# A change to a kernel

A Trainium2 kernel in Tile. Each change is traced through the code before it is run; then its result is given, and at the end why.

## The inputs

From the reference program:

~~~python
kernel_name = 'mk_seq_preln_d1_jaxref_r4_021d00'
~~~

The reference program's inputs, by name, type and shape:

~~~text
L0_attn_x: float32 [4, 2048, 256]
L0_attn_w_qkv: float32 [768, 256]
L0_attn_b_qkv: float32 [768]
L0_attn_w_o: float32 [256, 256]
L0_attn_b_o: float32 [256]
L0_ffn_w_gate: float32 [8, 256]
L0_ffn_w1: float32 [8, 256, 128]
L0_ffn_w2: float32 [8, 128, 256]
L0_ffn_w3: float32 [8, 256, 128]
L0_ffn_sw1: float32 [256, 256]
L0_ffn_sw2: float32 [256, 256]
L0_ffn_sw3: float32 [256, 256]
L0_ffn_expert_bias: float32 [8]
~~~

## The kernel

This version passes the check below. Parts that the changes do not touch are left out, as marked.

~~~python
from contextlib import ExitStack
from collections import deque
from heapq import heapify, heapreplace
from math import exp
from random import Random
import numpy as np
import concourse.bass as bass
import concourse.tile as tile
from concourse import mybir
F32 = mybir.dt.float32
F32R = mybir.dt.float32r
BF16 = mybir.dt.bfloat16
AF = mybir.ActivationFunctionType
ALU = mybir.AluOpType
AX = mybir.AxisListType
PSUM = bass.MemoryType.PSUM
DRAM = bass.MemoryType.DRAM
P = 128
D = 256
H = 16
C = 16
E = 8
HID = 128
QC = 512
TQ = QC // P
VW = 4 * (C + 1) + 15
EPS = 1e-5
SCALE = 1.0 / 16.0
BIG = 3e38
LEAD0 = 3
LEAD = 6
HORIZON = 46
COMMIT = 10
LATE = 0.01, 0.1, 16
TURNS = 60
NET = 6
BANKS = 7
class Plan:
    class Engine:
        def __init__(self, real, book):
            self.real, self.book = real, book
        def __getattr__(self, name):
            f = getattr(self.real, name)
            def call(*a, **k):
                r = f(*a, **k)
                aps = [x for x in list(a) + list(k.values()) if hasattr(x, "tensor")]
                self.book(name, aps[0], aps[1:], k)
                return r
            return call
    def __init__(self):
        self.clock = dict.fromkeys(("PE", "DVE", "ACT", "POOL", "SP"), 0.0)
        self.ready, self.read, self.before = {}, {}, {}
        self.rings = {}
        self.mode, self.drained, self.group, self.fresh = None, 0.0, [0.0, 0.0], [True, True]
    def wrap(self, key, real):
        return Plan.Engine(real, getattr(self, "book_" + key.lower()))
    def level(self):
        t = max(self.clock.values())
        self.clock = dict.fromkeys(self.clock, t)
        self.group = [t, t]
        for d in self.ready, self.read:
            for k in d:
                d[k] = min(d[k], t)
    def when(self, *tiles):
        return max([self.ready.get(x.tensor.name, 0.0) for x in tiles], default=0.0)
    def opened(self, ring, n, t):
        r = self.rings.setdefault(ring, [])
        if len(r) >= n:
            self.before[t.tensor.name] = r[-n]
        r.append(t.tensor.name)
        return t
    def free(self, ring, n):
        r = self.rings.get(ring, [])
        return self.read.get(r[-n], float("inf")) if len(r) >= n else 0.0
    def waits(self, out, ins, lat):
        w = max([self.ready.get(x.tensor.name, 0.0) + lat for x in ins], default=0.0)
        before = self.before.pop(out.tensor.name, None)
        return w if before is None else max(w, self.read.get(before, 0.0) + 55)
    def run(self, key, out, ins, ns, w, end):
        name = out.tensor.name
        t = max(self.clock[key], w)
        self.clock[key] = t + ns
        for x in ins:
            self.read[x.tensor.name] = max(self.read.get(x.tensor.name, 0.0), t + ns + end)
        self.ready[name] = max(self.ready.get(name, 0.0), t + ns + end)
        return t
# ... lines 87 to 119 left out
    def book_dve(self, name, out, ins, k):
        self.run("DVE", out, ins, 66 + 1.04 * max(x.free_size() for x in [out] + ins), self.waits(out, ins, 40), 85)
    def book_act(self, name, out, ins, k):
        self.run("ACT", out, ins, 20 + 0.875 * out.free_size() + 130 * (len(ins) - 1), self.waits(out, ins, 105), 105)
    def book_pool(self, name, out, ins, k):
        self.run("POOL", out, ins, 180 + 2.1 * out.free_size() + (800 if k or out.free_size() < 8 else 0), self.waits(out, ins, 60), 60)
    def book_sp(self, name, out, ins, k):
        self.run("SP", out, ins, 60, self.waits(out, ins, 100), 2300 + out.size() / 40)
class Ahead:
    def __init__(self):
        self.random = Random(1).random
    def run(self, seq, i, state):
        (pe, g0, g1, drained, f0, f1, mode, dve, act, ban, exps, free, nm, ns, na, no, vfree, ip, idd, late) = state
# ... lines 133 to 268 left out
        def again():
            nonlocal state
            k = 0
            while k < len(later):
                if self.run(later[k:k + 1], 0, state) is not None:
                    state = self.end
                    out.append(later.pop(k))
                    k = 0
                else:
                    k += 1
# ... lines 279 to 292 left out
        def mark(i):
            del marks[i + 1:]
            for k in range(i * step, n - step, step):
                self.run(seq[k:k + step], 0, marks[-1])
                marks.append(self.end)
# ... lines 298 to 300 left out
        for _ in range(turns):
# ... lines 302 to 325 left out
    cols, at, parts = {}, 0, []
    def put(name, a):
        nonlocal at
        a = np.broadcast_to(np.asarray(a, np.float32), (P, np.shape(a)[-1]))
        cols[name] = (at, at + a.shape[1])
        parts.append(a)
        at += a.shape[1]
# ... lines 333 to 347 left out
def pad_array(L):
    pad = np.zeros((32, L), np.float32)
    pad[15] = 1.0
    return pad
def body(tc, B, L, cols, x, wqkv, bqk, wst, bst, bv, wo, bo, wg, w1, w2, w3, sw1, sw2, sw3, ebias, cst, pad, out):
    nc = tc.nc
    plan = Plan()
    V, S, G, T = (plan.wrap(*x) for x in (("DVE", nc.vector), ("ACT", nc.scalar), ("POOL", nc.gpsimd), ("PE", nc.tensor)))
    Q = plan.wrap("SP", nc.sync)
    nchunk = B * L // QC
    NT = B * L // P
    NK = L // P
    NKC = L // QC
    NPER = L // QC
    MXS = 2 * 4 * 2 * NKC // NK
    ctx = ExitStack()
    pool = lambda name, bufs=1, space=None: ctx.enter_context(
        tc.tile_pool(name=name, bufs=bufs, **({"space": space} if space else {})))
    cp = pool("const")
    sb = pool("sb")
    ps_av = pool("ps_av", 1, PSUM)
    first_m = tc.tile_pool(name="first_m", bufs=3, space=PSUM)
    ps_m, ps_b = first_m.__enter__(), None
    dr = pool("dr", 1, DRAM)
    r2 = lambda a: a.rearrange("p a b -> p (a b)")
    def need(kind, ns=0, *tiles, more=0, act=940):
        return kind, ns, tiles, more, act
    def gate(open_):
        return "g", open_, (), 0, 0
    def mtile(name):
        if ps_b is None:
            return plan.opened("m", 3, ps_m.tile([P, 512], F32, tag="m", name=name))
        k = min(range(BANKS), key=lambda k: (plan.free(f"b{k}", 1), k))
        return plan.opened(f"b{k}", 1, ps_b.tile([P, 512], F32, tag=f"b{k}", name=name))
    stile = mtile
    def rows(t, c):
        return t[c * QC:(c + 1) * QC, :].rearrange("(t p) d -> p t d", p=P)
    f4s, f4_dead = [], {""}
    def f4(name, dt=F32):
        f4s.append(name)
        return sb.tile([P, 2, QC], dt, tag="f4", name=name, bufs=3)
    def f4_free(n):
        return all(x in f4_dead for x in ([""] * 3 + f4s)[-3:][:n])
    def hl(name, tag="hp", bufs=2):
        return [sb.tile([P, 2, QC], F32R, tag=tag, name=f"{name}{q}", bufs=bufs) for q in "hl"]
    xin = {}
    def load_x(ch, **kw):
        xin[ch] = sb.tile([P, TQ, D], F32, name=f"x_{ch}", **(kw or dict(tag="x", bufs=2)))
        Q.dma_start(xin[ch], rows(x, ch))
    load_x(0)
    cs = cp.tile([P, cst.shape[1]], F32, tag="cs", name="cs")
    K = {n: cs[:, a:b] for n, (a, b) in cols.items()}
    ident = K["ident"]
    def load_w(src, tag, bufs):
        tmp = sb.tile([P, 2, src.shape[1]], F32, tag=tag, name="wt", bufs=bufs)
        Q.dma_start(tmp, src.rearrange("(t p) n -> p t n", p=P))
        return tmp
    def split(name, tmp, out=None, eng=None):
        h, l = out or [cp.tile([P, 2, tmp.shape[2]], F32R, tag=f"{name}{q}", name=f"{name}{q}") for q in "hl"]
        S.copy(h, tmp)
        (eng or V).tensor_tensor(l, tmp, h.bitcast(F32), ALU.subtract)
        return h, l
    def small(name, src, shape):
        t = cp.tile(shape, F32, tag=name, name=name)
        Q.dma_start(t, src)
        return t
# ... lines 414 to 423 left out
    wob = sb.tile([P, 2, QC], F32, tag="et", name="wob", bufs=6)
# ... lines 425 to 427 left out
    def mm3(o, lhs, rhs, lsl, rsl):
        k = 0
        for t in range(2):
            for a, b in ((0, 0), (0, 1), (1, 0)):
                T.matmul(o, lhs[a][:, t, lsl], rhs[b][:, t, rsl], start=k == 0, stop=k == 5)
                k += 1
    def mm3g(o, lhs, rhs, lsl, rsl):
        k = 0
        for t in range(2):
            for a, b in ((0, 0), (0, 1), (1, 0)):
                T.matmul(o, lhs[a][:, t, lsl], rhs[b][:, t, rsl], start=k == 0, stop=k == 5)
                k += 1
            if t == 0:
                yield need("c2", 705)
    kst = [cp.tile([P, 2, L], F32R, tag=f"kst{i}", name=f"kst{i}") for i in range(2)]
    qst = [cp.tile([P, 2, QC], F32R, tag=f"qst{i}", name=f"qst{i}") for i in range(3)]
    kd = [dr.tile([H, 64, L], F32, tag=f"kd{i}", name=f"kd{i}") for i in range(B)]
    qd = [dr.tile([H, 64, L], F32, tag=f"qd{i}", name=f"qd{i}") for i in range(B)]
    vd = [dr.tile([P, 4, NK, VW], F32, tag=f"vd{i}", name=f"vd{i}") for i in range(B)]
    ad = [dr.tile([H, 32, L], F32, tag=f"ad{i}", name=f"ad{i}") for i in range(B)]
    resd = dr.tile([B * L, D], F32, tag="resd", name="resd")
    nhalf = cp.tile([P, TQ], F32, tag="nhalf", name="nhalf")
    V.memset(nhalf, -0.5)
    def fill_rows(t, r0, h0, h1, tok=slice(0, L)):
        src = pad[r0:r0 + 16, tok]
        Q.dma_start(t[h0:h1, 48:64, tok], src.unsqueeze(0).broadcast_to([h1 - h0, 16, src.shape[1]]))
    def layernorm(X, Y, name):
        st = sb.tile([P, TQ, 6], F32, tag="bnst", name=f"st_{name}", bufs=2)
        mv = sb.tile([P, TQ, 2], F32, tag="bnmv", name=f"mv_{name}", bufs=2)
        rs = sb.tile([P, 2, TQ], F32, tag="bnrs", name=f"rs_{name}", bufs=2)
# ... lines 458 to 470 left out
    def to_channels(src, name, keep=None, fast=False, out=None):
        h, l = out or hl(f"t_{name}")
        if not fast:
            for c in range(2):
                f = keep[:, c, :] if keep is not None else sb.tile([P, QC], F32, tag="qkf", name=f"f_{name}{c}", bufs=2)
                pt = stile(f"pt_{name}{c}")
                for i in range(TQ):
                    T.transpose(pt[:, i * P:(i + 1) * P], src[:, i, c * P:(c + 1) * P], ident)
                S.copy(f, pt)
                G.tensor_copy(h[:, c, :], f)
                G.tensor_tensor(l[:, c, :], f, h[:, c, :].bitcast(F32), ALU.subtract)
                if c == 0:
                    yield need("s1", 436, act=470)
            return h, l
        for c in range(2):
            pt = mtile(f"pt_{name}{c}")
            for i in range(TQ):
                T.transpose(pt[:, i * P:(i + 1) * P], src[:, i, c * P:(c + 1) * P], ident)
            S.copy(keep[:, c, :], pt)
            S.copy(h[:, c, :], pt)
            V.tensor_tensor(l[:, c, :], pt, h[:, c, :].bitcast(F32), ALU.subtract)
            yield
        return h, l
    mark = {}
    xTs = {}
    vts = [cp.tile([P, 4, 2, VW], F32, tag=f"vt{i}", name=f"vt{i}") for i in range(2)]
    for t in vts:
        G.memset(t, 1.0)
    def qk_proj(b, c, m, alloc=None):
# ... lines 500 to 511 left out
        hi = sb.tile([P, QC], F32R, tag="hi", name=f"hi_{n}", bufs=3)
        lo = sb.tile([P, QC], F32R, tag="lo", name=f"lo_{n}", bufs=3)
        f = sb.tile([P, QC], F32, tag="qkf", name=f"qkf_{n}", bufs=2)
        S.activation(f, pp, AF.Identity, bias=b_qk[:, m:m + 1])
        (S.copy if alloc else G.tensor_copy)(hi, f)
        mark["G"] = G.tensor_tensor(lo, f, hi.bitcast(F32), ALU.subtract).ins
# ... lines 518 to 521 left out
    def v_proj(b, c, half, alloc=None):
# ... lines 523 to 526 left out
        for j in range(2):
            i = 2 * half + j
            mm3(pv[:, j * D:(j + 1) * D], xT, w_v, slice(i * P, (i + 1) * P), slice(0, D))
            if not alloc and j == 0:
                yield need("c2", 705)
        if alloc:
            yield
        for j in range(2):
            S.copy(vt[:, :, j, 0:68].rearrange("p g (h c) -> p g h c", c=17)[:, :, :, 0:16],
                   pv[:, j * D:(j + 1) * D].rearrange("p (g h c) -> p g h c", g=4, c=16))
        k0 = c * TQ + 2 * half
        Q.dma_start(vd[b][:, :, k0:k0 + 2, :], vt)
    xls = {}
    def norm(b, c):
        n = f"{b}_{c}"
        xls[b, c] = sb.tile([P, TQ, D], F32, tag="xn" if b == 0 and c % 2 else "xl", name=f"xl_{n}", bufs=1)
        yield from layernorm(xin[b * NPER + c], xls[b, c], f"a{n}")
    def residual(b, c):
        ch = b * NPER + c
        X, xl = xin.pop(ch), xls[b, c]
        for i in range(TQ):
            G.tensor_tensor(X[:, i, :], X[:, i, :], xl[:, i, :], ALU.add)
            if i % 2:
                yield need("p", 1400)
        for i in range(TQ):
            G.tensor_tensor(X[:, i, :], X[:, i, :], b_o, ALU.add)
            if i % 2:
                yield need("p", 1400 if i == 1 else 0)
        Q.dma_start(rows(resd, ch), X)
    normed, turned_x, stored = set(), set((0, c) for c in range(NPER)), set((0, c) for c in range(NPER))
    def prev(b, c, n=1):
        k = b * NPER + c - n
        return k // NPER, k % NPER
    def qkv_first(b, c):
        yield gate(lambda: prev(b, c, 2) in stored)
        load_x(b * NPER + c)
        tok = slice(c * QC, (c + 1) * QC)
        fill_rows(kd[b], 0, 0, H, tok)
        fill_rows(qd[b], 16, 0, H, tok)
        yield gate(lambda: prev(b, c) in stored and prev(b, c) in turned_x)
        yield need("d", 420, xin[b * NPER + c], more=3)
        yield from norm(b, c)
        normed.add((b, c))
        sums.append(store(b, c))
    def store(b, c):
        yield need("p", 1400, xls[b, c])
        yield from residual(b, c)
        stored.add((b, c))
    def qkv(b, c):
        yield gate(lambda: (b, c) in normed)
        yield need("s1", 436, xls[b, c], more=1, act=470)
        xTs[b, c] = yield from to_channels(xls[b, c], f"x{b}_{c}", out=hl(f"t_x{b}_{c}", "hq"))
        turned_x.add((b, c))
        for k, m in enumerate((2, 3, 0, 1)):
            yield need("s2", 705, *xTs[b, c], more=5 - k, act=470 if k < 4 else 660)
            yield from qk_proj(b, c, m)
        for half in range(2):
            yield need("s2", 705, *xTs[b, c], more=1 - half, act=530)
            yield from v_proj(b, c, half)
        del xTs[b, c]
    oh = cp.tile([P, NT, 2, E], BF16, tag="oh", name="oh")
    wgt = cp.tile([P, NT, 2], F32, tag="wgt", name="wgt")
    RN = {b * NPER + c: f"{b}_{c}" for b in range(B) for c in range(NPER)}
    def route(ch, x2T):
        n = f"{ch}"
        r = lambda nm, shape, dt=F32: sb.tile(shape, dt, tag="r_" + nm, name=f"{nm}_{n}", bufs=1)
        yield need("m1", 300, x2T)
# ... lines 594 to 652 left out
    ah = cp.tile([P, 2, HID], F32R, tag="ah", name="ah")
    al = cp.tile([P, 2, HID], F32R, tag="al", name="al")
    abT = cp.tile([P, E, 8], F32, tag="abT", name="abT")
    acc8 = cp.tile([8, D], F32, tag="acc8", name="acc8")
    x8 = cp.tile([P, 2, 8], F32, tag="x8", name="x8")
    def tables():
        with tc.issue_after(mark["G"]):
            G.memset(ah.bitcast(F32), 0.0)
            G.memset(al.bitcast(F32), 0.0)
        aT = sb.tile([P, 2, E, 8], F32, tag="aT8", name="aT8", bufs=1)
        bT = sb.tile([P, E, 8], F32, tag="bT8", name="bT8", bufs=1)
        wes = {}
        def load(e):
            wes[e] = sb.tile([P, 2, 2, HID], F32, tag="x", name=f"we_{e}", bufs=2)
            for q in range(2):
                Q.dma_start(wes[e][:, q], (w1, w3)[q][e].rearrange("(t p) n -> p t n", p=P))
        load(0)
        for e in range(E):
            if e + 1 < E:
                load(e + 1)
            yield need("s1", 450, wes[e])
            pa = stile(f"ta{e}")
            for q in range(2):
                for t in range(2):
                    T.matmul(pa[:, 8 * q:8 * q + 8], wes[e][:, q, t, :], x8[:, t, :], start=t == 0, stop=t == 1)
            S.copy(aT[:, 0, e, :], pa[:, 0:8])
            S.copy(bT[:, e, :], pa[:, 8:16])
        yield need("p", 300, aT, bT)
        G.tensor_copy(aT[:, 1], aT[:, 0])
        G.tensor_tensor(abT, bT, aT[:, 0], ALU.mult)
        yield need("s1", 109, aT)
        pt = stile("tb")
        T.transpose(pt[:, 0:P], aT.rearrange("p d e j -> p (d e j)"), ident)
        for d in range(2):
            r0 = 64 * d
            S.copy(ah[r0:r0 + 64, d, :], pt[r0:r0 + 64, 0:P])
            V.tensor_tensor(al[r0:r0 + 64, d, :], pt[r0:r0 + 64, 0:P], ah[r0:r0 + 64, d, :].bitcast(F32), ALU.subtract)
        yield need("p")
    NR = 2 * NT
    NR0 = NR - 2 * TQ
    of = oh.rearrange("p t s e -> p (t s) e")
    wf = wgt.rearrange("p t s -> p (t s)")
    M = {}
    def moe_first():
        yield gate(lambda: not side)
        cs_ = sb.tile([P, 2, E], F32, tag="m_cs", name="m_cs", bufs=1)
        wsq = sb.tile([P, NR], F32, tag="m_wsq", name="m_wsq", bufs=1)
        oj = sb.tile([P, NR, E], F32, tag="xl", name="m_oj", bufs=1)
        M.update(cs=cs_, wsq=wsq, oj=oj)
        yield need("d", 2000)
        moe_rows(0, NR0, 0)
        yield need("p")
    def moe_rows(r0, r1, k):
        cs_, wsq, oj = M["cs"], M["wsq"], M["oj"]
        V.tensor_reduce(cs_[:, k, :], of[:, r0:r1, :].rearrange("p r e -> p e r"), AX.X, ALU.add)
        G.tensor_tensor(wsq[:, r0:r1], wf[:, r0:r1], wf[:, r0:r1], ALU.mult)
        G.tensor_tensor(oj[:, r0:r1, :], of[:, r0:r1, :], wsq[:, r0:r1].unsqueeze(2).broadcast_to([P, r1 - r0, E]), ALU.mult)
    def moe():
        moe_rows(NR0, NR, 1)
        cs_, oj = M["cs"], M["oj"]
        pc = mtile("m_pc")
        for k in range(2):
            T.matmul(pc[0:E, 0:P], cs_[:, k, :], K["ones"], start=k == 0, stop=k == 1)
        tot = sb.tile([E, P], F32, tag="mr", name="m_tot", bufs=2)
        V.tensor_copy(tot, pc[0:E, 0:P])
        cum = mtile("m_cum")
        T.matmul(cum[:, 0:E + 1], tot, K["below"][0:E, :], start=True, stop=True)
        ge = sb.tile([P, NR, E + 1], BF16, tag="vst", name="m_ge", bufs=2)
        oe = sb.tile([P, NR, E], BF16, tag="hq", name="m_oe", bufs=2)
        gb = sb.tile([P, E, 32], F32, tag="qkf", name="m_gb", bufs=2)
        G.memset(gb, 0.0)
        w_2 = []
        pg = ps_av.tile([P, QC], F32, tag="av", name="pg")
        GR = 8
        NG = NR // GR
        ows, oTs, ths = {}, {}, {}
        def ranges(r0, r1):
            n = r1 - r0
            V.tensor_tensor(ge[:, r0:r1], K["rows"][:, r0:r1].unsqueeze(2).broadcast_to([P, n, E + 1]),
                            cum[:, 0:E + 1].unsqueeze(1).broadcast_to([P, n, E + 1]), ALU.is_ge)
            V.tensor_tensor(oe[:, r0:r1], ge[:, r0:r1, 0:E], ge[:, r0:r1, 1:E + 1], ALU.subtract)
        def pick(g):
            sl = slice(g * GR, (g + 1) * GR)
            ob = sb.tile([P, GR, E, 8], BF16, tag="x", name=f"ob_{g}", bufs=2)
            ow = ows[g] = sb.tile([P, GR, E, 8], F32, tag="lo", name=f"ow_{g}", bufs=3)
            ee = oe[:, sl, :].unsqueeze(3).broadcast_to([P, GR, E, 8])
            V.tensor_tensor(ob, ee, of[:, sl, :].unsqueeze(2).broadcast_to([P, GR, E, 8]), ALU.mult)
            G.tensor_tensor(ow, ee, oj[:, sl, :].unsqueeze(2).broadcast_to([P, GR, E, 8]), ALU.mult)
            pt = mtile(f"mo_{g}")
            obf = ob.rearrange("p r e j -> p (r e j)")
            for q in range(GR // 2):
                T.matmul(pt[:, q * P:(q + 1) * P], obf[:, q * P:(q + 1) * P], identb, start=True, stop=True)
            oT = oTs[g] = sb.tile([P, GR // 2, P], F32R, tag="hi", name=f"oT_{g}", bufs=3)
            V.tensor_copy(r2(oT), pt)
        def hidden(g):
# ... lines 748 to 752 left out
            th = ths[g] = sb.tile([P, GR, HID], F32, tag="et", name=f"mth_{g}", bufs=6)
            r0 = g * GR
            for q in range(4):
                S.activation(th[:, q, :], pu[0][:, q * HID:(q + 1) * HID], AF.Sigmoid, scale=wf[:, r0 + q:r0 + q + 1])
            V.tensor_tensor(th[:, 4:8, :], pu[1].rearrange("p (q h) -> p q h", q=4),
                            wf[:, r0 + 4:r0 + 8].unsqueeze(2).broadcast_to([P, 4, HID]), ALU.mult)
            S.activation(r2(th[:, 4:8, :]), r2(th[:, 4:8, :]), AF.Sigmoid)
        def gather(g):
            th, ow = ths.pop(g), ows.pop(g)
            for q in range(GR):
                k = 64 * (q % 2)
                T.matmul(pg[k:k + 64, 0:HID], ow[:, q].rearrange("p e j -> p (e j)"), th[:, q, :],
                         start=g == 0 and q < 2, stop=g == NG - 1 and q >= GR - 2, tile_position=(0, k))
        STEP = 4
        for g in range(NG + 2):
            if g % STEP == 0 and g < NG:
                ranges(g * GR, min(NR, (g + STEP) * GR))
            if g < NG:
                pick(g)
            if 1 <= g <= NG:
                hidden(g - 1)
            if g >= 2:
                gather(g - 2)
            if g == NG // 2:
                for h in range(2):
                    w_2.append(f4(f"w2_{h}").rearrange("p t (e n) -> p (t e) n", n=D))
                    Q.dma_start(w_2[h], w2[4 * h:4 * h + 4].rearrange("e p n -> p e n"))
            yield
        sg = sb.tile([P, HID], F32, tag="mr", name="m_sg", bufs=2)
        V.tensor_copy(sg, pg[:, 0:HID])
        ph = mtile("m_ph")
        T.matmul(ph[:, 0:64], sg, K["pair"], start=True, stop=True)
        V.tensor_tensor(gb[:, :, 0:8], ph[:, 0:64].rearrange("p (e j) -> p e j", e=E), abT, ALU.mult)
        pr = mtile("m_pr")
        for e in range(E):
            k = 32 * (e % 4)
            T.matmul(pr[k:k + 32, 0:D], gb[:, e, :], w_2[e // 4][:, e % 4, :], start=e < 4, stop=e >= 4, tile_position=(0, k))
        s4 = sb.tile([P, D], F32, tag="qkf", name="m_s4", bufs=2)
# ... lines 791 to 797 left out
    def post_first(b, c, nh=H):
# ... lines 799 to 802 left out
        s1 = sb.tile([P, w], F32, tag="s1", name=f"s1_{n}", bufs=1)[0:nh * QC // w, :]
# ... lines 804 to 810 left out
        rd = dr.tile([H * QC], F32, tag="rd", name=f"rd_{n}", bufs=2)
# ... lines 812 to 820 left out
    def halves(b, c, ahl):
        yield gate(lambda: (b, c) in scaled)
        aT, parts = scaled.pop((b, c))
        yield need("p", 5200, aT)
        for t, np_ in parts:
            G.tensor_copy(ahl[0][0:np_, t, :], aT[0:np_, t, :])
            G.tensor_tensor(ahl[1][0:np_, t, :], aT[0:np_, t, :], ahl[0][0:np_, t, :].bitcast(F32), ALU.subtract)
        f4_dead.add(f"aT_{b}_{c}")
    def post_a(b, c, ahl=None, space=None):
        ch = b * NPER + c
        n = f"{b}_{c}"
        fast = ahl is not None
        R = sb.tile([P, TQ, D], F32, tag="r", name=f"res_{n}", bufs=1)
        Q.dma_start(R, rows(resd, ch))
        if not fast:
            ahl = hl(f"at_{n}")
            yield from halves(b, c, ahl)
            yield need("m2", 705, *ahl, R, more=1)
        x1 = sb.tile([P, TQ, D], F32, tag="x1", name=f"x1_{n}", bufs=2)
        for half in range(2):
            po = mtile(f"po_{n}_{half}")
            for j in range(2):
                i = 2 * half + j
                mm3(po[:, j * D:(j + 1) * D], ahl, W["w_o"], slice(i * P, (i + 1) * P), slice(0, D))
                if j == 0 and not fast:
                    yield need("c2", 705)
            V.tensor_tensor(r2(x1[:, 2 * half:2 * half + 2, :]), po, r2(R[:, 2 * half:2 * half + 2, :]), ALU.add)
            yield need("d", 420, x1) if half else need("m2", 705)
        x2 = sb.tile([P, TQ, D], F32, tag="xn", name=f"x2_{n}", bufs=1)
        yield from layernorm(x1, x2, f"b{n}")
        yield gate(lambda: f4_free(1))
        yield need("s1", 436, x2, more=1, act=470)
        x2T = f4(f"x2T_{n}")
        x2hl = yield from to_channels(x2, f"x2{n}", keep=x2T, fast=fast, out=space)
        return ch, n, x1, x2T, x2hl
    last = {}
    def post_last():
        last["ahl"] = hl("at_last")
        yield from halves(B - 1, NPER - 1, last["ahl"])
    def last_heads(ao):
        pt = mtile("lh0")
        for i in range(TQ):
            T.transpose(pt[:, i * P:(i + 1) * P], ao[:, i * P:(i + 1) * P], ident)
        p4 = pt.rearrange("p (t h w) -> p t h w", t=TQ, w=32)
        rc = sb.tile([P, TQ, 4], F32, tag="rc", name="rc", bufs=1)
        at = sb.tile([P, TQ, P], F32, tag="qkf", name="lh_at", bufs=2)
        G.memset(at, 0.0)
        V.reciprocal(rc, p4[:, :, :, 16])
        V.tensor_tensor(at[:, :, 64:].rearrange("p t (h c) -> p t h c", c=16), p4[:, :, :, 0:16],
                        rc.unsqueeze(3).broadcast_to([P, TQ, 4, 16]), ALU.mult)
        pt = mtile("lh1")
        for i in range(TQ):
            T.transpose(pt[:, i * P:(i + 1) * P], at[:, i, :], ident)
        h, l = last["ahl"]
        S.copy(h[64:, 1, :], pt[64:, :])
        V.tensor_tensor(l[64:, 1, :], pt[64:, :], h[64:, 1, :].bitcast(F32), ALU.subtract)
    def write(ch, x1):
        if ch == 0:
            S.copy(acc8, x1[0:8, 0, :])
            Q.dma_start(out[8:P, :], x1[8:P, 0, :])
            Q.dma_start(out[P:QC, :].rearrange("(t p) d -> p t d", p=P), x1[:, 1:, :])
        else:
            Q.dma_start(rows(out, ch), x1)
    def shared(ch, n, x1, x2T, x2hl):
        yield gate(lambda: f4_free(1))
        yield need("s2", 705, *x2hl, more=3)
        hT = f4(f"hT_{n}")
        ths = []
        for m in range(2):
            pa = stile(f"pa_{n}_{m}")
            yield from mm3g(pa, W["s_1"], x2hl, slice(m * P, (m + 1) * P), slice(0, QC))
            th = sb.tile([P, QC], F32, tag="sth", name=f"th_{n}_{m}", bufs=2)
            sg = sb.tile([P, QC], F32, tag="lo", name=f"sg_{n}_{m}", bufs=3)
            S.activation(th, pa, AF.Tanh, scale=0.5)
            S.copy(sg, pa)
            G.tensor_tensor(th, th, K["ones"][:, 0:1].broadcast_to([P, QC]), ALU.add)
            G.tensor_tensor(th, th, sg, ALU.mult)
            ths.append(th)
            yield need("s2", 705, more=2 - 2 * m)
            pb = stile(f"pb_{n}_{m}")
            yield from mm3g(pb, W["s_3"], x2hl, slice(m * P, (m + 1) * P), slice(0, QC))
            S.mul(hT[:, m, :], pb, 0.5)
            G.tensor_tensor(hT[:, m, :], hT[:, m, :], th, ALU.mult)
            if m == 0:
                yield need("s2", 705, more=1)
        yield need("p", 4600, hT)
        hhl = hl(f"hT_{n}")
        G.tensor_copy(r2(hhl[0]), r2(hT))
        G.tensor_tensor(r2(hhl[1]), r2(hT), r2(hhl[0]).bitcast(F32), ALU.subtract)
        f4_dead.add(f"hT_{n}")
        for half in range(2):
            yield need("m2", 705, *hhl, more=1 - half)
            pd = mtile(f"pd_{n}_{half}")
            for j in range(2):
                i = 2 * half + j
                mm3(pd[:, j * D:(j + 1) * D], hhl, W["s_2"], slice(i * P, (i + 1) * P), slice(0, D))
                if j == 0:
                    yield need("c2", 705)
            xv = r2(x1[:, 2 * half:2 * half + 2, :])
            V.tensor_tensor(xv, pd, xv, ALU.add)
        write(ch, x1)
    def post_b(ch, n, x1, x2T, x2hl, rt, eng=G, hhl=None):
        hT = f4(f"hT_{n}")
        hhl = hhl or hl(f"hT_{n}")
        for m in range(2):
            pa = mtile(f"pa_{n}_{m}")
            mm3(pa, W["s_1"], x2hl, slice(m * P, (m + 1) * P), slice(0, QC))
            th = sb.tile([P, QC], F32, tag="sth", name=f"th_{n}_{m}", bufs=2)
            S.activation(th, pa, AF.Tanh, scale=0.5)
            if eng is G:
                yield
            if eng is None:
                S.copy(hT[:, m, :], pa)
                G.tensor_tensor(th, th, K["ones"][:, 0:1].broadcast_to([P, QC]), ALU.add)
                G.tensor_tensor(th, th, hT[:, m, :], ALU.mult)
            else:
                V.scalar_tensor_tensor(th, th, 1.0, pa, ALU.add, ALU.mult)
            yield
            next(rt, None)
            yield
            pb = mtile(f"pb_{n}_{m}")
            mm3(pb, W["s_3"], x2hl, slice(m * P, (m + 1) * P), slice(0, QC))
            if eng is None:
                S.mul(hT[:, m, :], pb, 0.5)
                G.tensor_tensor(hT[:, m, :], hT[:, m, :], th, ALU.mult)
            else:
                V.scalar_tensor_tensor(hT[:, m, :], pb, 0.5, th, ALU.mult, ALU.mult)
            S.copy(hhl[0][:, m, :], hT[:, m, :])
            (eng or G).tensor_tensor(hhl[1][:, m, :], hT[:, m, :], hhl[0][:, m, :].bitcast(F32), ALU.subtract)
            yield
            next(rt, None)
            yield
        yield
        for half in range(2):
            pd = mtile(f"pd_{n}_{half}")
            for j in range(2):
                i = 2 * half + j
                mm3(pd[:, j * D:(j + 1) * D], hhl, W["s_2"], slice(i * P, (i + 1) * P), slice(0, D))
            xv = r2(x1[:, 2 * half:2 * half + 2, :])
            V.tensor_tensor(xv, pd, xv, ALU.add)
            yield
        write(ch, x1)
    def spare(i):
        t = kst[1 - kslot[kset[-1]]][:, i // 2, (i % 2) * 2 * QC:(i % 2 + 1) * 2 * QC]
        return t.rearrange("p (t n) -> p t n", t=2)
    def post(b, c):
        p = yield from post_a(b, c)
        ch, x2T = p[0], p[3]
        if ch == 0:
            G.tensor_copy(x8, x2T[:, :, 0:8])
            if B == 1:
                queue.append(tables())
        side.append(route(ch, x2T))
        yield from shared(*p)
    def finish():
        def front():
            p = last["q"] = yield from post_a(B - 1, NPER - 1, last["ahl"], (spare(0), spare(1)))
            yield from route(p[0], p[3])
            yield from moe()
        def behind():
            while "q" not in last:
                yield
            yield from post_b(*last["q"], iter(()), None)
        live = [front(), behind()]
        while live:
            for g in list(live):
                try:
                    next(g)
                except StopIteration:
                    live.remove(g)
    queue, posts, side, norms, sums, firsts = (deque() for _ in range(6))
    done = {}
    posted = []
    todo = [8, 0]
    first_need = need("p")
    wants = {}
    units = [(b, g, c) for b in range(B - 1) for g in range(4) for c in range(NPER)]
    units += [(B - 1, g, c) for g in (3, 2, 1, 0) for c in range(NPER - 1)] + [(B - 1, g, NPER - 1) for g in range(4)]
    fresh = [u == 0 or units[u][:2] != units[u - 1][:2] for u in range(len(units))]
    kset = np.cumsum(fresh) - 1
    kslot = [int(k % 2) for k in range(kset[-1] + 1)]
# ... lines 1002 to 1004 left out
    def kq(u, p):
        s = kslot[kset[u]]
        if s == 2:
            return lambda r0, r1, k0, k1: spare_k[k0 // QC][r0:r1, p, k0 % QC:k0 % QC + k1 - k0], qst[u % 3][:, p, :]
        return lambda r0, r1, k0, k1: kst[s][r0:r1, p, k0:k1], qst[u % 3][:, p, :]
    def load_unit(u):
        b, g, c = units[u]
        if fresh[u] and u != len(units) - 3:
            src = kd[b][4 * g:4 * g + 4].rearrange("(p h) r n -> (h r) p n", p=2)
            if kslot[kset[u]] == 2:
                spare_k.extend(hl("k_hq", "hq"))
                spare_k.extend(sb.tile([P, 2, QC], F32R, tag="x", name=f"k_x{i}", bufs=2) for i in range(2))
                for i in range(4):
# ... lines 1018 to 1022 left out
    def load_v(u):
        b, g, c = units[u]
        if fresh[u]:
            vst[kset[u]] = sb.tile([P, NK, VW], F32, tag="vst", name=f"vst_{kset[u]}", bufs=2)
            mark["D"] = Q.dma_start(vst[kset[u]], vd[b][:, g]).ins
    turned = set()
    mms = [cp.tile([P, 32], F32R, tag=f"mm{i}", name=f"mm{i}") for i in range(2)]
# ... lines 1030 to 1032 left out
    def mx_stream():
        for u in range(len(units)):
            ms = sb.tile([P, 4, TQ, NKC], F32, tag="ms", name=f"ms_{u}", bufs=2)
# ... lines 1036 to 1052 left out
    def finish_mx(u, ms):
        mm = mms[u % 2]
        V.tensor_reduce(mm[:, 0:4 * TQ], ms.rearrange("p h q k -> p (h q) k"), AX.X, ALU.max, negate=True)
        mt = sb.tile([P, 32], F32, tag="mt", name=f"mt_{u}", bufs=2)
        V.transpose(mt, mm.bitcast(F32))
        to = qst[u % 3].bitcast(F32).rearrange("(j r) p (a n) -> j r p a n", j=2, n=P)[:, 63]
        for b in range(4):
            Q.dma_start(to[:, :, :, 32 * b:32 * b + 32], mt[32 * b:32 * b + 4 * TQ])
        turned.add(u)
    def finish_unit(u, av):
# ... lines 1063 to 1065 left out
        def out_():
            ao = sb.tile([P, QC], F32, tag="ao", name=f"ao_{u}", bufs=1)
# ... lines 1068 to 1081 left out
    ps_p = tc.tile_pool(name="ps_p", bufs=4, space=PSUM)
    ps_p4 = ps_p.__enter__()
    def alloc(name):
        return ps_p4.tile([P, 512], F32, tag="p", name=name)
    def run(gen):
        for _ in gen:
            pass
    def stack(c, q, p, dst):
        n = f"{q}{c}{p}"
        ps = alloc(f"sk_{n}")
        mm3(ps, first[q], xTs[0, c], slice(p * P, (p + 1) * P), slice(0, QC))
        yield
        f = sb.tile([P, QC], F32, tag="qkf", name=f"sf_{n}", bufs=2)
        hi = sb.tile([P, QC], F32R, tag="hi", name=f"sh_{n}", bufs=3)
        S.activation(f, ps, AF.Identity, bias=b_st[:, 2 * q + p:2 * q + p + 1])
        S.copy(hi, f)
        yield
        V.scalar_tensor_tensor(dst, hi.bitcast(F32), b_st[:, 4 + q:5 + q], f, ALU.mult, ALU.add)
    def key_stack(c, p):
        return stack(c, 0, p, kst[0][:, p, c * QC:(c + 1) * QC])
    def parts_of(name, tmp):
        t = sb.tile([P, 2, 2, D], F32R, tag="et", name=name, bufs=6)
        return split(name, tmp, (t[:, 0], t[:, 1]))
    def turn_half(c, half):
# ... lines 1106 to 1115 left out
        else:
            f = sb.tile([P, QC], F32, tag="lo", name=f"f_x0_{c}{half}", bufs=3)
            S.copy(f, pt)
            G.tensor_tensor(l, f, h.bitcast(F32), ALU.subtract)
    def bias_o():
        pb0 = alloc("bo")
        for t in range(2):
            T.matmul(pb0[:, :D], wob[:, t, D:D + P], wob[:, t, 0:D], start=t == 0, stop=t == 1)
        yield
        V.tensor_tensor(b_o, pb0[:, :D], b_o, ALU.add)
    def spread_q():
        for p in range(2):
            for j in range(2):
                r = slice(64 * j, 64 * j + 64)
                S.copy(qz[p][r, j, :], qst[0][r, p, :].bitcast(F32))
                yield
    def steps(gen, n=1):
        for _ in range(n):
            next(gen, None)
    def weave(*jobs):
        for k in range(16):
            next(mxs)
            for gen, at in jobs:
                if k in at:
                    next(gen, None)
        for gen, at in jobs:
            run(gen)
# ... lines 1143 to 1158 left out
    W = {}
    ENG = mybir.EngineType
    ordered = tc.manual_schedule(engines={ENG.Activation})
    ordered.__enter__()
    with tc.manual_schedule(engines={ENG.PE, ENG.DVE, ENG.Pool}):
        for i in range(2):
            qz.append(sb.tile([P, 2, QC], F32R, tag="et", name=f"qz{i}", bufs=6))
# ... lines 1166 to 1168 left out
        th = [turn_half(0, h) for h in range(2)]
# ... lines 1170 to 1172 left out
        w_v = cp.tile([P, 2, D], F32R, tag="w_vh", name="w_vh"), cp.tile([P, 2, D], F32R, tag="w_vl", name="w_vl")
# ... lines 1174 to 1176 left out
        for _ in range(2):
# ... lines 1178 to 1217 left out
    ps_b = pool("ps_b", 1, PSUM)
    def rest():
        for c, m in [(c, m) for m in (1, 3) for c in range(4)]:
            yield need("s2", 705, *xTs[0, c], more=3 - c, act=470)
            yield from qk_proj(0, c, m)
        for c in range(4):
            del xTs[0, c]
    def fill(i, h0, h1):
        with tc.issue_after(mark["D"]):
            fill_rows(kd[i], 0, h0, h1)
            fill_rows(qd[i], 16, h0, h1)
        yield need("p")
    def setup():
        G.memset(w_g, 0.0)
        G.tensor_copy(identb, ident)
        Q.dma_start(w_g[:, :, 0:E], wg.rearrange("(t p) n -> p t n", p=P))
        Q.dma_start(e_b, ebias.partition_broadcast(P))
        for n, src in (("w_o", wo), ("s_1", sw1), ("s_3", sw3), ("s_2", sw2)):
            t = load_w(src, "sth", 2)
            yield need("a", 530, t)
            W[n] = split(n, t, eng=G)
        with tc.issue_after(mark["D"]):
            fill_rows(kd[0], 0, 0, 4)
    w_g = cp.tile([P, 2, 32], F32, tag="w_g", name="w_g")
    e_b = cp.tile([P, E], F32, tag="e_b", name="e_b")
    identb = cp.tile([P, P], BF16, tag="identb", name="identb")
    INF = float("inf")
    NS = len(units) * NK
    nm, ns, na = (NK + LEAD0) * MXS, 0, 0
    NM = NS * MXS
    loaded, valued = {0, 1}, {0}
    es, et_free = {}, {}
    av = None
    nqkv = {}
    def enter(u):
        b, g, c = units[u]
        if u == 1:
            posts.append(setup())
        if u == 4 * NPER * (B - 1) - 8:
            queue.append(tables())
            todo[0] += 9
    def loads():
        u, kt = ns // (4 * NK), ns // 4 % NK
        v = len(loaded)
        if v < len(units) and (v < u + 2 or v == u + 2 and kt >= 4):
            b, g, _ = units[v]
            w = max([k for k in range(v) if kset[k] != kset[v] and kslot[kset[k]] == kslot[kset[v]]], default=-1)
            if w < u and (nqkv[b] if b else others if g > 1 else None) not in queue:
                load_unit(v)
                loaded.add(v)
        if kt >= NK // 2 and u + 1 < len(units) and u + 1 not in valued:
            load_v(u + 1)
            valued.add(u + 1)
    def do_m():
        nonlocal nm
        nm += 1
        next(mxs)
    def do_s():
        nonlocal ns
        u, kt, p, j = ns // (4 * NK), ns // 4 % NK, ns // 2 % 2, ns % 2
        if ns % (4 * NK) == 0:
            enter(u)
        kt_, qt_ = kq(u, p)
        st = stile(f"st_{u}_{kt}_{p}{j}")
        T.matmul(st, kt_(64 * j, 64 * j + 64, kt * P, (kt + 1) * P), qt_[64 * j:64 * j + 64, :], start=True, stop=True)
        if j == 0:
            es[ns // 2] = plan.opened("e", NET, sb.tile([P, 2, QC], F32, tag="et", name=f"et_{u}_{kt}_{p}", bufs=NET))
        et = es[ns // 2]
# ... lines 1286 to 1288 left out
    def do_a():
        nonlocal na, av
        u, kt = na // NK, na % NK
        if kt == 0:
            av = plan.opened("v", 1, ps_av.tile([P, QC], F32, tag="av", name=f"av_{u}"))
# ... lines 1294 to 1303 left out
    def step(jobs):
        g = jobs[0]
        if wants.get(id(g), first_need)[0] in ("m1", "m2", "s1", "s2"):
            todo[jobs is not queue] -= 1
        try:
            wants[id(g)] = next(g) or first_need
        except StopIteration:
            wants.pop(id(g), None)
            jobs.popleft()
    def heads():
        for jobs in (side, sums, norms, firsts) + ((queue, posts) if due() > 0.5 * rate() else (posts, queue)):
            if jobs:
                yield wants.get(id(jobs[0]), first_need), (lambda jobs=jobs: step(jobs))
# ... lines 1317 to 1330 left out
    def heavy(kinds, late=0):
        t = plan.clock["PE"]
        for n, go in heads():
            if n[0][0] in kinds and plan.when(*n[2]) <= (max(t, plan.clock["DVE"]) if n[0] == "d" else t) + late:
                return n, go
    def lights():
        while True:
            go, _ = light()
            if not go:
                return
            go()
    def do_p():
        nonlocal owed
        x = heavy("ms", 400)
        if not x:
            return
        x[1]()
        owed -= 1
        if x[0][0][1] == "2":
            lights()
            heavy("c", INF)[1]()
# ... lines 1352 to 1400 left out
    def rate():
        done = made / NK
        r = (sum(todo) + 12 * max(0, nchunk - 1 - len(posted)) + len(units) - done) / max(0.5, len(units) - SPARE - done)
        return max(r / NK, due())
    def due():
        done = made / NK
        return max([(todo[0] - 32 * (B - 1 - b) + 16 * b - SOON - done) / max(1.0, 16 * b - SOON - done)
                    for b in range(1, B) if nqkv[b] in queue], default=0.0) / NK
# ... lines 1409 to 1411 left out
        m_max, _, _, blocks, pieces = search.limits
# ... lines 1413 to 1443 left out
    LAG, SOON, SPARE = 2, 2.5, 1.5
# ... lines 1445 to 1456 left out
        for _ in fill(0, h, 2 * h):
            pass
    plan.level()
    with tc.manual_schedule(engines={ENG.PE, ENG.DVE, ENG.Pool}):
# ... lines 1461 to 1489 left out
        step(next(r for r in rows_ if r and (wants.get(id(r[0]), first_need)[0] != "g" or wants[id(r[0])][1]())))
    ao = sb.tile([P, QC], F32, tag="ao", name="ao_last", bufs=1)
# ... lines 1492 to 1495 left out
def stack_bias(b):
    t = np.zeros((2, 2, 2, 4, 16), np.float32)
    for q, b0 in enumerate((256, 0)):
        t[q, :, :, 0:3] = b[b0:b0 + 64].reshape(2, 2, 1, 16)
    t[0, :, :, 3, 15] = 1.0
    r = np.arange(P) % 64 // 16
    return np.concatenate([t.reshape(4, P).T] + [-(r == k)[:, None].astype(np.float32) for k in (2, 1)], 1)
def stack_weights(w):
    t = np.zeros((2, 4, 4, 16, D), np.float32)
    for q, b0 in enumerate((256, 0)):
        t[q, :, 0:3] = w[b0:b0 + 64].reshape(4, 1, 16, D)
    return t.reshape(2, D, D).transpose(0, 2, 1)
# ... lines 1508 to 1531 left out
def kernel(**inputs):
# ... lines 1533 to 1535 left out
    B, L, _ = inputs["L0_attn_x"].shape
    a, cols = _layout(inputs, B, L)
    nc = bacc.Bacc("TRN2", target_bir_lowering=False, num_devices=1)
    args = {n: nc.dram_tensor(n, v.shape, mybir.dt.from_np(v.dtype), kind="ExternalInput").ap() for n, v in a.items()}
    out = nc.dram_tensor("out", (B * L, D), F32, kind="ExternalOutput").ap()
# ... lines 1541 to 1545 left out
~~~

## The check

Each version is built for the chip and then run in the instruction-level simulator with its race detector on. The run must end, and the outputs must be finite and agree with the reference within bounds. A version can fail by a data race, a semaphore race, a deadlock, NaN or inf, wrong values, a read of memory that it has not written, or a refusal by the build. The simulator fills memory that was never written with NaN and refuses most reads of bytes that still belong to an earlier tile. Tile gives a tile its slot at its first write; tiles of one tag take their slots in the order in which the code first writes them, while other ready work may be reordered; a deadlock over slots is found when the kernel is built.

## Change 1, to the kernel above

~~~diff
--- before.py
+++ after.py
@@ -33,6 +33,7 @@
 COMMIT = 10
 LATE = 0.01, 0.1, 16
 TURNS = 60
+WARM = 1.5
 NET = 6
 BANKS = 7
 class Plan:
@@ -558,7 +559,7 @@
         k = b * NPER + c - n
         return k // NPER, k % NPER
     def qkv_first(b, c):
-        yield gate(lambda: prev(b, c, 2) in stored)
+        yield gate(lambda: prev(b, c, 2) in stored and ns > 4 * NK * WARM)
         load_x(b * NPER + c)
         tok = slice(c * QC, (c + 1) * QC)
         fill_rows(kd[b], 0, 0, H, tok)
@@ -765,6 +766,7 @@
                          start=g == 0 and q < 2, stop=g == NG - 1 and q >= GR - 2, tile_position=(0, k))
         STEP = 4
         for g in range(NG + 2):
+            last["at"] = g
             if g % STEP == 0 and g < NG:
                 ranges(g * GR, min(NR, (g + STEP) * GR))
             if g < NG:
@@ -853,7 +855,7 @@
         x2T = f4(f"x2T_{n}")
         x2hl = yield from to_channels(x2, f"x2{n}", keep=x2T, fast=fast, out=space)
         return ch, n, x1, x2T, x2hl
-    last = {}
+    last = {"at": -1}
     def post_last():
         last["ahl"] = hl("at_last")
         yield from halves(B - 1, NPER - 1, last["ahl"])
@@ -919,38 +921,31 @@
             xv = r2(x1[:, 2 * half:2 * half + 2, :])
             V.tensor_tensor(xv, pd, xv, ALU.add)
         write(ch, x1)
-    def post_b(ch, n, x1, x2T, x2hl, rt, eng=G, hhl=None):
-        hT = f4(f"hT_{n}")
-        hhl = hhl or hl(f"hT_{n}")
+    def post_b(ch, n, x1, x2T, x2hl):
+        hT, hhl = f4(f"hT_{n}"), hl(f"hT_{n}")
+        g2 = sb.tile([P, 2, QC], F32, tag="et", name=f"g2_{n}", bufs=6)
+        ths = [sb.tile([P, QC], F32, tag="sth", name=f"th_{n}_{m}", bufs=2) for m in range(2)]
         for m in range(2):
             pa = mtile(f"pa_{n}_{m}")
             mm3(pa, W["s_1"], x2hl, slice(m * P, (m + 1) * P), slice(0, QC))
-            th = sb.tile([P, QC], F32, tag="sth", name=f"th_{n}_{m}", bufs=2)
-            S.activation(th, pa, AF.Tanh, scale=0.5)
-            if eng is G:
-                yield
-            if eng is None:
-                S.copy(hT[:, m, :], pa)
-                G.tensor_tensor(th, th, K["ones"][:, 0:1].broadcast_to([P, QC]), ALU.add)
-                G.tensor_tensor(th, th, hT[:, m, :], ALU.mult)
-            else:
-                V.scalar_tensor_tensor(th, th, 1.0, pa, ALU.add, ALU.mult)
-            yield
-            next(rt, None)
+            S.activation(ths[m], pa, AF.Tanh, scale=0.5)
+            S.copy(hT[:, m, :], pa)
             yield
             pb = mtile(f"pb_{n}_{m}")
             mm3(pb, W["s_3"], x2hl, slice(m * P, (m + 1) * P), slice(0, QC))
-            if eng is None:
-                S.mul(hT[:, m, :], pb, 0.5)
-                G.tensor_tensor(hT[:, m, :], hT[:, m, :], th, ALU.mult)
-            else:
-                V.scalar_tensor_tensor(hT[:, m, :], pb, 0.5, th, ALU.mult, ALU.mult)
-            S.copy(hhl[0][:, m, :], hT[:, m, :])
-            (eng or G).tensor_tensor(hhl[1][:, m, :], hT[:, m, :], hhl[0][:, m, :].bitcast(F32), ALU.subtract)
+            S.mul(g2[:, m, :], pb, 0.5)
             yield
-            next(rt, None)
+        while last["at"] < 0:
             yield
-        yield
+        for m in range(2):
+            G.tensor_tensor(ths[m], ths[m], K["ones"][:, 0:1].broadcast_to([P, QC]), ALU.add)
+            G.tensor_tensor(ths[m], ths[m], hT[:, m, :], ALU.mult)
+            G.tensor_tensor(g2[:, m, :], g2[:, m, :], ths[m], ALU.mult)
+            S.copy(hhl[0][:, m, :], g2[:, m, :])
+            G.tensor_tensor(hhl[1][:, m, :], g2[:, m, :], hhl[0][:, m, :].bitcast(F32), ALU.subtract)
+            yield
+        while last["at"] < 3:
+            yield
         for half in range(2):
             pd = mtile(f"pd_{n}_{half}")
             for j in range(2):
@@ -980,14 +975,15 @@
         def behind():
             while "q" not in last:
                 yield
-            yield from post_b(*last["q"], iter(()), None)
+            yield from post_b(*last["q"])
         live = [front(), behind()]
-        while live:
-            for g in list(live):
-                try:
-                    next(g)
-                except StopIteration:
-                    live.remove(g)
+        with tc.manual_schedule(engines={ENG.Pool, ENG.DVE}):
+            while live:
+                for g in list(live):
+                    try:
+                        next(g)
+                    except StopIteration:
+                        live.remove(g)
     queue, posts, side, norms, sums, firsts = (deque() for _ in range(6))
     done = {}
     posted = []
@@ -1251,7 +1247,7 @@
     nqkv = {}
     def enter(u):
         b, g, c = units[u]
-        if u == 1:
+        if u == 2:
             posts.append(setup())
         if u == 4 * NPER * (B - 1) - 8:
             queue.append(tables())
~~~

### Trace

1. The hunks in order.
 - `WARM = 1.5` is a constant.
 - The first gate of `qkv_first` also asks `ns > 4 * NK * WARM`. This touches the timing of `load_x` (tag "x") and the fills of `kd`/`qd`.
 - `moe` writes `last["at"] = g` on each trip, and `last` starts at `{"at": -1}`.
 - `post_b` is rewritten. It adds `g2` (tag "et", 6 slots, [128, 2, 512] F32) and keeps two "sth" tiles, `hT` in "f4" and `hhl` in "hp". It has two waits on `last["at"]`.
 - `finish` calls `post_b(*last["q"])` and runs its loop under `tc.manual_schedule(engines={ENG.Pool, ENG.DVE})`.
 - `setup()` is appended at `u == 2` instead of `u == 1`.

2. Names. `ns` is a local of `body`, assigned by `nm, ns, na = ...`, and the gate's lambda reads it when called. The parameter `ns` of `need` is a different scope. `last` is assigned before `finish` is called, and `moe` reads it as a closure. With NK = 16 the gate opens once ns > 96, in the second unit. `do_s` goes on raising ns, so the gate opens.

3. Later `setup`. It writes `W[...]`, `w_g`, `e_b` and `identb`. Their readers are `post_a`, `shared`, `post_b`, `route` and `moe`. The first two run from `posts`, a FIFO in which `setup` goes in at unit 2, and a post needs attention output of all four groups. `fill_rows(kd[0], 0, 0, 4)` serves group 0, whose keys come first from `key_stack` into `kst[0]`. `load_unit` skips the key load for units that are not fresh, so units 1 to 3 do not read those rows. This closes; `refill` and the part of the driver left out are not guessed at.

4. Does the handshake between the two generators end? `front` is first in `live`. When it sets at = 0, `behind` leaves the first while and issues the Pool products for m = 0. The next round issues m = 1. The second while ends once at is 3. `moe` runs g up to NG + 1, so 3 is reached. The Python loops end.

5. Values of the new `post_b`. `ths[m]` becomes tanh(pa/2) + 1, then times `hT` (a copy of pa). `g2` is 0.5·pb, then times that. This is silu(pa)·pb, as before. `hhl[0]` is the rounded copy and `hhl[1]` the remainder. The Pool operands are all SBUF, and `pa` and `pb` are read only by ACT, so the rule that GpSimd cannot touch PSUM is kept. The arithmetic closes.

6. SBUF slots under the new order.
 - "et" holds `g2` plus the `mth_g` tiles, of which at most two or three live, against 6 slots. Sizes are equal (1024 F32).
 - "sth" has two tiles for two slots.
 - "hp" takes the two slots of `at_last`, whose readers are the `po` matmuls before `q` is set.
 - "f4" holds x2T, hT and `w2_0`. `w2_1` can take the slot of x2T or hT; x2T is read in `route`, and hT's last read is issued by g = 1, before the load at g = NG // 2.
 No cycle appears in these.

7. PSUM slots under the new order. `mtile` picks the bank with the smallest `plan.free(...)`, which is the modelled time of the last read issued so far. It does not know of reads still to be traced. A tile that is read, kept, and read again later looks free. Is there such a tile? `cum = mtile("m_cum")` is read inside `ranges`, and `ranges` is called at `g % STEP == 0 and g < NG` with STEP = 4.

8. How many calls of `ranges`? NR = 2·NT and NG = NR // 8. The loop over `c in range(4)` in `rest` gives NPER = 4 and L = 2048, hence NT = 16·B. `stack_weights` takes rows 256 and 0 onward, heads 0 to 3, so the first units are group 0. With B = 1, `units` would begin with group 3. So B ≥ 2, NR ≥ 64 and NG ≥ 8. `ranges` runs at g = 0 and g = 4 at least, and both read `cum`.

9. Banks between those two reads. After `ranges(0, 32)` the modelled read of `cum` is t0.
 - g = 0: `mo_0`, total 1.
 - g = 1: `mo_1` and the two `pu` tiles of `hidden(0)`, total 4.
 - g = 2: `mo_2` and two more, total 7.
 - g = 3: `mo_3` and two more, total 10, then `pd` tiles from `post_b`.
 The allocation of `pu` is in left-out lines. Yet `pu[0]` and `pu[1]` are each 4·128 F32, a full bank, and `ps_av`'s one bank is held by `pg`. Seven banks plus that one make eight, so `pu` has to lie in the seven. Every one of these tiles is read after t0, since `V.tensor_copy(r2(oT), pt)` follows `ranges` on the modelled DVE and `hidden` depends on oT. Only six banks are other than cum's, so by the seventh allocation cum's bank has the smallest key and is chosen, at g = 2 or sooner.

10. What does that tile wait for? Its first write needs the slot of `cum`, which is released only after all accessors of `cum`, among them the `V.tensor_tensor(ge[:, r0:r1], ..., cum...)` of g = 4. Before the change DVE was free-scheduled in `finish`. That instruction depends only on `cum`, constants and a disjoint part of `ge`, so it could be taken early and release the bank.

11. After the change DVE is held in written order. The instructions before `ranges` at g = 4 include `V.tensor_copy(r2(oT), pt)` of `mo_2` and `mo_3` and the product of `pu[1]` for `hidden(1)` and `hidden(2)`. Say the seventh tile is `pu[1]` of `hidden(1)`: its matmuls wait for cum's slot, the DVE product at g = 2 waits for them, and `ranges` at g = 4 stands behind that product in DVE order while holding cum's slot. That is a cycle. If cum's bank goes to `pu[0]`, its reader is ACT, still in order if that scope is open, and the DVE product for `pu[1]` on th follows the ACT work in `ordered`. Tiles at g = 3 are also first written in tag order. A `mo_` tile closes the cycle directly through its copy.

12. Remaining places. The writes in `gather` go to `pg`. Nothing new races, since Tile tracks every access to these pool tiles, and `g2` is written in both halves before it is read.

13. Weighing. Numeric and SBUF slot questions close. The PSUM slot of `cum`, reused in written order before its second read while DVE is no longer free to hoist that read, closes a wait cycle on every schedule the builder may form. The reserve is the left-out `hidden` and the scopes around `finish`. The forecast is a slot deadlock found at the build.

Verdict before the run: it deadlocks (chance of passing: 14 in 100).

### Result

The version deadlocked.

~~~text
DeadlockException: Deadlock detected!
Tile mu_11_37947 (needed by I-37952, InstMatmult from kernel.py::46) is waiting for a slot of tag 'b6' of pool 'ps_b' (bufs=1); all of that tag's slots are held by m_cum_37877.
Tile pd_3_3_1_38059 (needed by I-38060, InstMatmult from kernel.py::46) is waiting for a slot of tag 'b4' of pool 'ps_b' (bufs=1); all of that tag's slots are held by mu_21_37983.
If the tiles on a line above must be live at the same time, raise bufs= for their tag or give some of them another tag.
  line 1537, in kernel: with tile.TileContext(nc) as tc:
~~~

## Trying a fix

Step 11 found it: mu_11_37947 is pu[1] of hidden(1), waiting for b6 under m_cum_37877; pd_3_3_1_38059 waits for b4 under mu_21_37983, whose DVE read is queued behind. Copying cum to SBUF before later bank picks ends its early reuse.

~~~diff
--- before.py
+++ after.py
@@ -717,6 +717,8 @@
         tot = sb.tile([E, P], F32, tag="mr", name="m_tot", bufs=2)
         V.tensor_copy(tot, pc[0:E, 0:P])
-        cum = mtile("m_cum")
-        T.matmul(cum[:, 0:E + 1], tot, K["below"][0:E, :], start=True, stop=True)
+        pcum = mtile("m_cum")
+        T.matmul(pcum[:, 0:E + 1], tot, K["below"][0:E, :], start=True, stop=True)
+        cum = sb.tile([P, E + 1], F32, tag="mr", name="m_cums", bufs=2)
+        V.tensor_copy(cum, pcum[:, 0:E + 1])
         ge = sb.tile([P, NR, E + 1], BF16, tag="vst", name="m_ge", bufs=2)
         oe = sb.tile([P, NR, E], BF16, tag="hq", name="m_oe", bufs=2)
~~~

The only PSUM read of m_cum now precedes every later bank choice, so held DVE order cannot close that cycle; mu_21 should drain too. The F32 copy keeps the counts exact. Tag "mr" gains a third printed tile over two slots: m_sg can reuse m_tot's, and nine floats fit the existing size. The remaining risk is a second ordering or slot fault in left-out lines. Chance of passing: 82 in 100.

The patched version passed the check.

The run confirms that one early copy of `cum` ends the deadlock; the patched version was not run on a chip. The patch cures the fault for the check. It adds a third printed tile to tag "mr" and one DVE copy, while the change stays whole. The bank of `m_cum` may still be handed on early; what the patch removes is every read of it after that. Matching `mu_11` and `mu_21` to `pu[1]` of `hidden(1)` and `hidden(2)` rests on left-out lines, as their names are given there.

## Why change 1 failed

The deciding rule joins the message (one slot, still held) with the written DVE order: a PSUM tile's last read must not stand behind an instruction that needs the tile next given its bank. `mtile` knows only the reads already booked. Before change 1 no such scope is printed around the loop of `finish`; a DVE free to take the later read early likely protected these lines.

On a chip. The build stops while the instructions are being ordered, so no program exists and nothing reaches a chip.

The trace in hindsight. The forecast was right, and by the true cause; steps 7, 8, 9 and 10 and the `pu[1]` case of step 11 decided it. The name `pd_3_3_1` gives b = 3, so B = 4, NT = 64, NR = 128 and NG = 16; "NG ≥ 8" and the reads at g = 0 and g = 4 "at least" hold. The gate's 4 · 16 · 1.5 = 96 also holds. One branch of step 11 is unsupported: the DVE product of `pu[1]` writes `th[:, 4:8, :]` and does not depend on the ACT work that writes `th[:, 0:4, :]` from `pu[0]`, and `ordered` names only Activation. A cycle was therefore not shown for the case that cum's bank goes to `pu[0]`. Step 10 also lets the read of g = 4 release the bank by itself; with NG = 16 `ranges` reads `cum` at g = 8 and g = 12 too, and the bank is free only after all four calls. Step 9 inferred the banks of `hidden` from left-out lines, and step 10 inferred DVE's earlier freedom from scopes partly left out. The message agrees with the first inference; no run tested the second alone. The patched version passed with DVE still in written order, so the early last read of `cum` is enough.

To carry over. When a change puts an engine into written order, look for a tile, in PSUM or SBUF, that is read again after its slot has been handed on, and check whether that later read now stands behind an instruction that needs the new tile. Here `mtile` ranks banks only by reads already booked.
